# A change to a kernel

A Trainium2 kernel in raw Bass. Each change is traced through the code before it is run; then its result is given, and at the end why.

## The inputs

The reference program's inputs, by name, type and shape:

~~~text
L0_attn_hidden_states: float32 [4, 1024, 128]
L0_attn_Wq: float32 [128, 128]
L0_attn_bq: float32 [128]
L0_attn_Wk: float32 [8, 128]
L0_attn_Wv: float32 [8, 128]
L0_attn_bv: float32 [8]
L0_attn_Wo: float32 [128, 128]
L0_attn_bo: float32 [128]
L0_ffn_w_gate: int32 [384, 128]
L0_ffn_w_up: int32 [384, 128]
L0_ffn_w_down: int32 [128, 384]
L1_attn_Wq: float32 [128, 128]
L1_attn_bq: float32 [128]
L1_attn_Wk: float32 [128, 128]
L1_attn_bk: float32 [128]
L1_attn_Wv: float32 [128, 128]
L1_attn_bv: float32 [128]
L1_attn_Wo: float32 [128, 128]
L1_attn_bo: float32 [128]
L1_attn_beta: float32 [1]
L1_ffn_w_gate: int32 [384, 128]
L1_ffn_w_up: int32 [384, 128]
L1_ffn_w_down: int32 [128, 384]
~~~

## The kernel

This version passes the check below. Parts that the changes do not touch are left out, as marked.

~~~python
import numpy as np
import concourse.bass as bass
from concourse import mybir
from contextlib import ExitStack
F32 = mybir.dt.float32
BF16 = mybir.dt.bfloat16
I32 = mybir.dt.int32
ACT = mybir.ActivationFunctionType
ALU = mybir.AluOpType
AX = mybir.AxisListType
ds = bass.ds
B, T, D = 4, 1024, 128
P = 128
H0, HD = 16, 8
HID, BLK = 384, 3
NT = B * T // P
TPC = 4
CH = TPC * P
NC = B * T // CH
EPS = 1e-5
W_SCALE = float(np.float32(1.0 / 127.0))
Q_SCALE = HD ** -0.5
HG = 2
HPG = H0 // HG
PAIRS = B * HG
UNITS = 2 * PAIRS
KT = T // P
GROUPS = KT * 2
A_STEPS = TPC * HPG
AHEAD = 12
ROWS = 9 * HD
MROWS = 3
ARENA = 44 * CH
W_Q0, W_O0, W_Q1, W_K1, W_V1, W_O1, W_KV0 = range(7)
W_GATE, W_UP, W_DOWN = (7, 16), (10, 19), (13, 22)
NW = 25
def build(nc, x_in, Wq0, bq0, Wk0, Wv0, bv0, Wo0, bo0, wg0, wu0, wd0,
          Wq1, bq1, Wk1, bk1, Wv1, bv1, Wo1, bo1, beta1, wg1, wu1, wd1, out):
    ctx = ExitStack()
    with ctx:
        def sb(name, shape, dt=F32):
            return ctx.enter_context(nc.sbuf_tensor(name, shape, dt))
        def sem(name):
            return ctx.enter_context(nc.semaphore(name))
        q_scr = nc.dram_tensor("q_scr", [HD, 3, UNITS, HPG, CH], BF16, kind="Internal").ap()
        k_scr = nc.dram_tensor("k_scr", [B, HG, HD, 3, 3 * T], BF16, kind="Internal").ap()
        c_scr = nc.dram_tensor("c_scr", [PAIRS, 2, P, CH], F32, kind="Internal").ap()
        r_scr = nc.dram_tensor("r_scr", [PAIRS, 2, 4, 2, CH], F32, kind="Internal").ap()
        n_scr = nc.dram_tensor("n_scr", [PAIRS, P // HG, T], F32, kind="Internal").ap()
# ... lines 50 to 57 left out
        ones_row = sb("ones_row", [MROWS, T], BF16)
# ... lines 59 to 76 left out
        kb = sb("kb", [P, 2, T], BF16)
# ... lines 78 to 86 left out
        def carve(buffer, at):
            at = [at]
            def part(words):
                at[0] += words
                assert at[0] <= buffer.shape[-1], (at, buffer.shape)
                return buffer[:, at[0] - words:at[0]]
            return part
        part = carve(arena, 0)
        v_all = part(PAIRS * KT * 64).rearrange("p (i k s c) -> p i k s c", i=PAIRS, k=KT, s=2)
        qf = part(NC * CH).rearrange("p (c t) -> p c t", c=NC)
        nat_words = part(NW * D)
        int_words = part(18 * D)
# ... lines 99 to 103 left out
        q_parts = part(3 * CH).bitcast(BF16).rearrange("p (s n t) -> p s n t", s=2, n=3)
        y_sb = part(2 * CH).rearrange("p (s t) -> p s t", s=2)
        hid0 = nat_words[:, 0:2 * BLK * CH].rearrange("p (s n t) -> p s n t", s=2, n=BLK)
        silu0 = int_words[:, 0:2 * CH].rearrange("p (s t) -> p s t", s=2)
        up0 = part(2 * CH).rearrange("p (s t) -> p s t", s=2)
# ... lines 109 to 111 left out
        def two(n=1):
            return part(2 * n * CH).rearrange("p (s n t) -> p s n t", s=2, n=n)[:, :, 0 if n == 1 else slice(0, n), :]
        hid1, silu1, up1 = two(BLK), two(), two()
        (s_q, s_qn, s_k, s_kn, kv, kvn, c_kv, c_kvn, c_k, c_kn, p1, p2, p3, p4, attn) = (
            two() for _ in range(15))
# ... lines 117 to 122 left out
        ps = ctx.enter_context(nc.psum_tensor("ps", [P, 8, CH], F32))
        ident_ready = sem("ident_ready")
        consts_ready = sem("consts_ready")
        x_loaded = [sem(f"x_loaded{n}") for n in range(NC)]
        w_loaded = sem("w_loaded")
        wi_loaded = sem("wi_loaded")
        small_loaded = sem("small_loaded")
        stack_zeros = sem("stack_zeros")
        kb_ones = sem("kb_ones")
        wz_ready = sem("wz_ready")
        w_cast = sem("w_cast")
# ... lines 134 to 176 left out
        gu_done = [sem(f"gu_done{n}") for n in range(2)]
        gu_taken = [sem(f"gu_taken{n}") for n in range(2)]
        h_ready = [sem(f"h_ready{n}") for n in range(2)]
        y_done = [sem(f"y_done{n}") for n in range(2)]
        y_taken = sem("y_taken")
        x_added = [sem(f"x_added{n}") for n in range(2)]
        cn_loaded = sem("cn_loaded")
# ... lines 184 to 201 left out
        def wait(eng, s, count):
            if not isinstance(count, int) or count > 0:
                eng.wait_ge(s, count)
        def address(eng, *aps):
            for ap in aps:
                if not isinstance(ap.offset, int):
                    eng.compute_val(ap.offset * mybir.dt.size(ap.dtype))
        def pairs(eng, body, first, last):
            for i in range(first):
                body(i)
            with eng.Fori(first, PAIRS - last) as i:
                body(i)
            for i in range(PAIRS - last, PAIRS):
                body(i)
        def batches(eng, body):
            body(0)
            with eng.Fori(1, B - 1) as b:
                body(b)
            body(B - 1)
        def is_first(b):
            return isinstance(b, int) and b == 0
        def is_last(b):
            return isinstance(b, int) and b == B - 1
        def is_last_pair(i):
            return isinstance(i, int) and i == PAIRS - 1
        def b_bank(i, g, k):
            if is_last_pair(i) and (g > A_OVER or g == A_OVER and k >= 2):
                return (4, 5, 0, 1)[k]
            return 4 + k % 2
        @block.sync
        def _(sp):
            for c in range(NC):
                sp.dma_start(xres[:, c * TPC:(c + 1) * TPC, :],
                             x_in.rearrange("b t d -> (b t) d")[c * CH:(c + 1) * CH, :]
                             .rearrange("(n p) d -> p n d", p=P)).then_inc(x_loaded[c], 16)
            def store_k(b, g, stored):
                src = k_parts[32 * b:32 * b + HD, :, :].rearrange("p n t -> p (n t)").unsqueeze(1)
                sp.dma_start(k_scr[b, g, :, :, :], src.broadcast_to([HD, 3, 3 * T])).then_inc(stored, 16)
            def store_q(c, g):
                b, tc = divmod(c, 2)
                rows = slice(HPG * HD * g, HPG * HD * (g + 1))
                sp.wait_ge(q_step, 4 * c + 4)
                for m in range(3):
                    dst = q_scr[:, m, 2 * (HG * b + g) + tc, :, :].rearrange("d h t -> h d t")
                    sp.dma_start(dst, q_parts[rows, tc, m, :]).then_inc(q_stored[tc][g], 16)
            def stacks(q_dst, k_dst, i, par):
                q_src = q_rd[:, ds(2 * i + par, 1), :].broadcast_to([3 * HD, 3, HPG * CH])
                k_src = k_rd[ds(i, 1)].squeeze(0)
                address(sp, q_src, k_src)
                return [(q_dst[0:ROWS, par, :, :].rearrange("p h t -> p (h t)"), q_src), (k_dst[0:ROWS, par, :], k_src)]
            def load_a(i, par):
                u = 2 * i + par
                moves = stacks(qa, ka, i, par)
                wait(sp, a_scores, A_STEPS * (u - 1))
                for dst, src in moves:
                    sp.dma_start(dst, src).then_inc(a_in[par], 16)
            def load_b(i, par):
                u = 2 * i + par
                moves = stacks(qb, kb, i, par)
                moves.append((v_st[:, par, :, :, :].rearrange("p k s c -> p (k s c)"),
                              v_all[:, ds(i, 1), :, :, :].rearrange("p i k s c -> p (i k s c)")))
                wait(sp, pv_done, GROUPS * (u - 1))
                for dst, src in moves:
                    sp.dma_start(dst, src).then_inc(b_in[par], 16)
            def load_m(i, par):
                u = 2 * i + par
                sp.wait_ge(nm_step, 4 * u + 4)
                for p in range(MROWS):
                    sp.dma_start(qb[ROWS + p:ROWS + p + 1, par, :, :],
                                 nm_parts[:, par, p, :]).then_inc(m_in[par], 16)
            def store_ctx(i, par):
                dst = c_scr[ds(i, 1), par, :, :].squeeze(0)
                address(sp, dst)
                sp.wait_ge(ctx_taken, 2 * i + par + 1)
                sp.dma_start(dst, ctx_raw[:, par, :]).then_inc(ctx_stored[par], 16)
            def load_sums(p):
                src = c_scr[ds(p, 1), :, :, :]
                src = bass.AP(tensor=c_scr.tensor, offset=src.offset + 16 * CH,
                              ap=[[32 * CH, 8], [64, 16], [1, 64]])
                address(sp, src)
                for n in range(2):
                    sp.wait_ge(ctx_stored[n], 16 * (p + 1))
                sp.dma_start(sums[:, :], src).then_inc(sums_in, 16)
            def store_rsum(p):
                dst = r_scr[ds(p, 1)].squeeze(0).rearrange("u g s (a t) -> (u g s a) t", t=64)
                address(sp, dst)
                sp.wait_ge(rsum_ready, p + 1)
                sp.dma_start(dst, rsum[:, :]).then_inc(rsum_stored, 16)
            def load_ctx(p):
                moves = []
                for par in range(2):
                    for s in range(2):
                        rows = slice(32 * s, 32 * s + 32)
                        moves.append((ctx_in[rows, par, :], c_rd[ds(p, 1), par, :, 8 * s:8 * s + 8, :].squeeze(0)))
                        moves.append((rec_in[rows, par, :], r_scr[ds(p, 1), par, :, s, :].squeeze(0).unsqueeze(1)
                                      .broadcast_to([4, HD, CH])))
                address(sp, *(src for _, src in moves))
                sp.wait_ge(rsum_stored, 16 * (p + 1))
                for dst, src in moves:
                    sp.dma_start(dst, src).then_inc(ctx_loaded, 16)
            def store_ctx_n(p):
                dst = n_scr[ds(p, 1)].squeeze(0)
                address(sp, dst)
                sp.wait_ge(ctx_n_ready, p + 1)
                sp.dma_start(dst, ctx_n.rearrange("p u t -> p (u t)")).then_inc(ctx_n_stored, 16)
            sp.wait_ge(kb_ones, 32)
            sp.wait_ge(k_done, 1)
            store_k(0, 0, k_stored[0])
            store_q(0, 0)
            sp.wait_ge(k_stored[0], 16)
            sp.wait_ge(q_stored[0][0], 48)
            load_a(0, 0)
            store_q(1, 0)
            sp.wait_ge(q_stored[1][0], 48)
            load_a(0, 1)
            sp.wait_ge(v_ones, 3)
            sp.wait_ge(v_all_ready, 8)
            load_b(0, 0)
            for b in range(B):
                for g in range(HG):
                    if b or g:
                        store_k(b, g, k_stored[1])
            for c in range(2):
                store_q(c, 1)
            for c in range(2, NC):
                for g in range(HG):
                    store_q(c, g)
            load_m(0, 0)
            sp.wait_ge(k_stored[1], 16 * (B * HG - 1))
            for tc in range(2):
                for g in range(HG):
                    sp.wait_ge(q_stored[tc][g], 48 * B)
            load_a(1, 0)
            def load_cn(b):
                src = n_scr[ds(2 * b, 2)].rearrange("i r t -> (i r) t")
                if b == 0:
                    sp.wait_ge(a_scores, A_STEPS * UNITS)
                sp.wait_ge(ctx_n_stored, 16 * min(2 * b + 2, PAIRS))
                wait(sp, proj_done, 2 * b)
                sp.dma_start(cn, src).then_inc(cn_loaded, 16)
            def during(i):
                last = isinstance(i, int) and i + 1 >= PAIRS
                last2 = isinstance(i, int) and i + 2 >= PAIRS
                if not is_first(i):
                    store_ctx(i - 1, 1)
                load_b(i, 1)
                if not is_first(i):
                    load_sums(i - 1)
                if not last:
                    load_a(i + 1, 1)
                if not is_first(i):
                    store_rsum(i - 1)
                if last:
                    load_cn(0)
                load_m(i, 1)
                if not is_first(i):
                    load_ctx(i - 1)
                store_ctx(i, 0)
                if not last:
                    load_b(i + 1, 0)
                if not last2:
                    load_a(i + 2, 0)
                if not is_first(i):
                    store_ctx_n(i - 1)
                if not last:
                    load_m(i + 1, 0)
            pairs(sp, during, 1, 2)
            def store(b, tc):
                dst = out[ds(b, 1), tc * CH:(tc + 1) * CH, :].squeeze(0).rearrange("(n p) d -> p n d", p=P)
                address(sp, dst)
                sp.wait_ge(x_added[1], 2 * b + tc + 1)
                sp.dma_start(dst, result[:, tc, :, :]).then_inc(out_stored[tc], 16)
            load_cn(1)
            store_ctx(PAIRS - 1, 1)
            load_sums(PAIRS - 1)
            store_rsum(PAIRS - 1)
            load_ctx(PAIRS - 1)
            store_ctx_n(PAIRS - 1)
            for b in range(2, B + 2):
                if b < B:
                    load_cn(b)
                for tc in range(2):
                    store(b - 2, tc)
            for tc in range(2):
                sp.wait_ge(out_stored[tc], 16 * B)
        def add_y0(pool, c):
            pool.wait_ge(y_taken, c + 1)
            pool.wait_ge(x_biased, c + 1)
            tiles = xres[:, TPC * c:TPC * (c + 1), :]
            nc.gpsimd.tensor_tensor(tiles, tiles, y_sb[:, c % 2, :].rearrange("p (n d) -> p n d", d=D),
                                    ALU.add).then_inc(x_added[0], 1)
        @block.gpsimd
        def _(pool):
            nc.gpsimd.memset(ident[:, :], 0.0).then_inc(ident_ready, 1)
            pool.wait_ge(ident_ready, 1)
            nc.gpsimd.affine_select(out=ident[:, :], in_=ident[:, :], compare_op=ALU.not_equal, fill=1.0,
                                    base=0, pattern=[[-1, P]], channel_multiplier=1).then_inc(ident_ready, 1)
            nc.gpsimd.memset(ones_row[:, :], 1.0).then_inc(consts_ready, 1)
            nc.gpsimd.memset(ones[:, :], 1.0).then_inc(consts_ready, 1)
            pool.wait_ge(wz_ready, 1)
            def col(v):
                return v.rearrange("(d a) -> d a", a=1)
            pool.dma_start(bq0c, col(bq0)).then_inc(small_loaded, 16)
            for b in range(B):
# ... lines 406 to 416 left out
            nc.gpsimd.memset(v_all[:, :, :, :, :], 0.0).then_inc(v_ones, 1)
            for stack in (kb, ka, qa, qb):
                nc.gpsimd.memset(stack[:].bitcast(F32), 0.0).then_inc(stack_zeros, 1)
            pool.wait_ge(v_ones, 1)
            for s in range(2):
                nc.gpsimd.memset(v_all[:, :, :, s, 16 + s:17 + s], 1.0).then_inc(v_ones, 1)
            pool.wait_ge(small_loaded, 16 * 15)
            def bias_x(c):
                pool.wait_ge(xn_ready, TPC * (c + 1))
                tiles = xres[:, TPC * c:TPC * (c + 1), :]
                nc.gpsimd.tensor_tensor(tiles, tiles, bo_b[:, 0, :].unsqueeze(1).broadcast_to([P, TPC, D]),
                                        ALU.add).then_inc(x_biased, 1)
            def hidden(layer, c, tc, act_g, up, hid):
                wait(pool, y_done[layer], c - 1)
                for k in range(BLK):
                    n = BLK * c + k
                    slot = (BLK * tc + k) % 2
                    pool.wait_ge(gu_taken[layer], 2 * n + 2)
                    nc.gpsimd.tensor_tensor(hid[:, tc, k, :], act_g[:, slot, :], up[:, slot, :],
                                            ALU.mult).then_inc(h_ready[layer], 1)
            for c in range(NC):
                hidden(0, c, c % 2, silu0, up0, hid0)
                bias_x(c)
                if c:
                    add_y0(pool, c - 1)
            add_y0(pool, NC - 1)
            def normalise(p):
                pool.wait_ge(ctx_loaded, 128 * (p + 1))
                wait(pool, ctx_n_stored, 16 * p)
                nc.gpsimd.tensor_tensor(ctx_n, ctx_in, rec_in, ALU.mult).then_inc(ctx_n_ready, 1)
# ... lines 447 to 449 left out
            def combine(b, tc):
                c = 2 * b + tc
                n = 6 * c
                pool.wait_ge(scans, 4 * c + 4)
                wait(pool, attn_ready, c - 1)
                for a, (dst, other, runs) in enumerate(((p3, p4, (c_k, c_kn)), (p1, p2, (c_kv, c_kvn)))):
                    for d, q, run in ((dst, s_q, runs[0]), (other, s_qn, runs[1])):
                        nc.gpsimd.tensor_tensor(d[:, tc, :], q[:, tc, :], run[:, tc, :],
                                                ALU.mult).then_inc(pool_step, 1)
                    pool.wait_ge(pool_step, n + 3 * a + 2)
                    nc.gpsimd.tensor_tensor(dst[:, tc, :], dst[:, tc, :], other[:, tc, :],
                                            ALU.add).then_inc(pool_step, 1)
            def mix(b):
                for tc in range(2):
                    hidden(1, 2 * b + tc, tc, silu1, up1, hid1)
                    combine(b, tc)
            batches(pool, mix)
        @block.scalar
        def _(act):
            act.wait_ge(wz_ready, 1)
            for s, w in ((W_Q0, Wq0), (W_O0, Wo0), (W_Q1, Wq1), (W_K1, Wk1), (W_V1, Wv1), (W_O1, Wo1)):
                act.dma_start(w_nat[:, s, :], w).then_inc(w_loaded, 16)
            act.dma_start(w_nat[0:HD, W_KV0, :], Wk0).then_inc(w_loaded, 16)
            act.dma_start(w_nat[HD:2 * HD, W_KV0, :], Wv0).then_inc(w_loaded, 16)
            for n, (g, u, d) in enumerate(((wg0, wu0, wd0), (wg1, wu1, wd1))):
                at = 9 * n
                act.dma_start(w_int[:, at:at + 3, :], g.rearrange("(n p) d -> p n d", p=P)).then_inc(wi_loaded, 16)
                act.dma_start(w_int[:, at + 3:at + 6, :], u.rearrange("(n p) d -> p n d", p=P)).then_inc(wi_loaded, 16)
                act.dma_start(w_int[:, at + 6:at + 9, :], d.rearrange("p (n d) -> p n d", d=D)).then_inc(wi_loaded, 16)
            act.wait_ge(stats_step, 2 * NT + 1)
            nc.scalar.activation(rstd[:, :], vare[:, :], ACT.Sqrt).then_inc(std_ready, 1)
            act.wait_ge(consts_ready, 2)
            act.wait_ge(stack_zeros, 4)
            for par in range(2):
                act.dma_start(kb[ROWS:ROWS + MROWS, par, :], ones_row[:, :]).then_inc(kb_ones, 16)
            for g in range((NW + 3) // 4):
                n = min(4, NW - 4 * g)
                act.wait_ge(w_turned, g + 1)
                nc.scalar.copy(wT[:, 4 * g:4 * g + n, :], ps[:, g % 2, 0:n * D].rearrange("p (n d) -> p n d", d=D)
                               ).then_inc(w_ready, 1)
            def silu_and_up(layer, n, at, banks, act_g, up):
                slot = at % 2
                wait(act, h_ready[layer], n - 1)
                for r in range(2):
                    act.wait_ge(gu_done[layer], 2 * n + r + 1)
                    src = ps[:, banks[(2 * at + r) % 3], :]
                    if r == 0:
                        nc.scalar.activation(act_g[:, slot, :], src, ACT.Silu).then_inc(gu_taken[layer], 1)
                    else:
                        nc.scalar.copy(up[:, slot, :], src).then_inc(gu_taken[layer], 1)
            for c in range(NC):
                act.wait_ge(x_turned, c + 1)
                nc.scalar.copy(xnT[:, c * CH:(c + 1) * CH], ps[:, 2 + c % 2, :]).then_inc(xnT_ready, 1)
                if c % 2 and c // 2 in range(1, 1 + EARLY):
                    silu_and_up(0, c // 2 - 1, c // 2 - 1, GU0_BANKS, silu0, up0)
            act.wait_ge(small_loaded, 16 * 15)
            for h in range(2):
                act.wait_ge(kv_proj, h + 1)
                nc.scalar.activation(kvT[:, h * CH:(h + 1) * CH], ps[:, 6 + h, :], ACT.Identity,
                                     bias=kvbc).then_inc(kvT_ready, 1)
            act.wait_ge(bq_scaled, 1)
            for c in range(NC):
                act.wait_ge(q_proj, c + 1)
                nc.scalar.activation(qf[:, c, :], ps[:, c % 4, :], ACT.Identity, bias=bq0c,
                                     scale=Q_SCALE).then_inc(q_f32, 1)
            def take_y0(c):
                act.wait_ge(y_done[0], c + 1)
                wait(act, x_added[0], c - 1)
                nc.scalar.copy(y_sb[:, c % 2, :], ps[:, 6, :]).then_inc(y_taken, 1)
            for c in range(NC):
                for k in range(EARLY if c == 0 else 0, BLK):
                    silu_and_up(0, BLK * c + k, (BLK * c + k) % (2 * BLK), GU0_BANKS, silu0, up0)
                if c:
                    take_y0(c - 1)
            take_y0(NC - 1)
            nc.scalar.activation(be, be, ACT.Exp).then_inc(be_exp, 1)
            def std1(b):
                act.wait_ge(ln_step, LN_STEPS * b + bt + 1)
                nc.scalar.activation(rstd[:, 0:bt], vare[:, 0:bt], ACT.Sqrt).then_inc(std1_ready, 1)
            def take_xnT1(b):
                for n in range(2):
                    act.wait_ge(x1_turned, 2 * b + n + 1)
                    nc.scalar.copy(xnT[:, n * CH:(n + 1) * CH], ps[:, 3 - n, :]).then_inc(xnT1_ready, 1)
            def take_ctx(i, par):
                u = 2 * i + par
                act.wait_ge(pv_done, GROUPS * (u + 1))
                wait(act, ctx_stored[par], 16 * i)
                nc.scalar.copy(ctx_raw[:, par, :], ps[:, 6 + par, :]).then_inc(ctx_taken, 1)
            def exps(i):
                for g in range(2 * GROUPS):
                    n = 2 * GROUPS * i + g
                    if g == 1 and not (isinstance(i, int) and i == 0):
                        take_ctx(i - 1, 1)
                    if g == GROUPS + 1:
                        take_ctx(i, 0)
                    wait(act, pv_done, n - 1)
                    for k in range(4):
                        act.wait_ge(b_scores, 4 * n + k + 1)
                        nc.scalar.activation(probs[:, g % 2, k, :], ps[:, b_bank(i, g, k), :],
                                             ACT.Exp).then_inc(exp_done, 1)
                    if is_last_pair(i) and g == STD_AT:
                        std1(0)
                    if is_last_pair(i) and g == TURN_AT:
                        take_xnT1(0)
            pairs(act, exps, 1, 1)
            take_ctx(PAIRS - 1, 1)
            def mix(b):
                for tc in range(2):
# ... lines 558 to 568 left out
                    nc.scalar.activation(s_kn[:, tc, :], ps[:, 1, :], ACT.Sigmoid, bias=nk_bias,
                                         scale=nbe).then_inc(sig_ready, 1)
                    if tc == 1 and not is_last(b):
                        std1(b + 1)
                    for k in range(BLK):
                        silu_and_up(1, BLK * c + k, BLK * tc + k, GU1_BANKS, silu1, up1)
                if not is_last(b):
                    take_xnT1(b + 1)
            batches(act, mix)
        @block.vector
        def _(dve):
            nc.vector.memset(w_nat[:, W_KV0, :], 0.0)
            nc.vector.memset(cols[:, :], 0.0).then_inc(wz_ready, 1)
            def invert_std(r, v, t, s, n):
                nc.vector.reciprocal(r, r).then_inc(s, 1)
                dve.wait_ge(s, n + 1)
                nc.vector.tensor_tensor(t, r, r, ALU.mult).then_inc(s, 1)
                dve.wait_ge(s, n + 2)
                nc.vector.scalar_tensor_tensor(out=t, in0=t, scalar=-0.5, in1=v, op0=ALU.mult,
                                               op1=ALU.mult).then_inc(s, 1)
                dve.wait_ge(s, n + 3)
                nc.vector.scalar_tensor_tensor(out=r, in0=t, scalar=1.5, in1=r, op0=ALU.add,
                                               op1=ALU.mult).then_inc(s, 1)
                dve.wait_ge(s, n + 4)
# ... lines 593 to 626 left out
            def split_q(c):
                s = c % 2
                dve.wait_ge(q_f32, c + 1)
                for g in range(HG):
                    wait(dve, q_stored[s][g], 48 * (c // 2))
                nc.vector.tensor_copy(q_parts[:, s, 0, :], qf[:, c, :]).then_inc(q_step, 1)
                dve.wait_ge(q_step, 4 * c + 1)
                nc.vector.tensor_tensor(q_rest[:, s, :], qf[:, c, :], q_parts[:, s, 0, :],
                                        ALU.subtract).then_inc(q_step, 1)
                dve.wait_ge(q_step, 4 * c + 2)
                nc.vector.tensor_copy(q_parts[:, s, 1, :], q_rest[:, s, :]).then_inc(q_step, 1)
                dve.wait_ge(q_step, 4 * c + 3)
                nc.vector.tensor_tensor(q_parts[:, s, 2, :], q_rest[:, s, :], q_parts[:, s, 1, :],
                                        ALU.subtract).then_inc(q_step, 1)
# ... lines 641 to 650 left out
            def max_step(a, pos):
                par, s = divmod(pos, A_STEPS)
                tt, h = divmod(s, HPG)
                dve.wait_ge(a_scores, a + 1)
                slot = 2 * (pos % 2)
                nc.vector.tensor_reduce(negmax[:, par, h, tt:tt + 1], ps[:, slot:slot + 2, :], AX.XY,
                                        ALU.max, negate=True).then_inc(max_taken, 1)
            def split_max(i, par, step):
                u = 2 * i + par
                src = ps[0:32, 6 + par, 0:P]
                parts = nm_parts[:, par, :, :]
                if step == 0:
                    wait(dve, m_in[par], 48 * i)
                    dve.wait_ge(negmax_turned, u + 1)
                    nc.vector.tensor_copy(parts[:, 0, :], src).then_inc(nm_step, 1)
                    return
                dve.wait_ge(nm_step, 4 * u + step)
                if step == 1:
                    nc.vector.tensor_tensor(nm_rest[:, :], src, parts[:, 0, :], ALU.subtract).then_inc(nm_step, 1)
                if step == 2:
                    nc.vector.tensor_copy(parts[:, 1, :], nm_rest[:, :]).then_inc(nm_step, 1)
                if step == 3:
                    nc.vector.tensor_tensor(parts[:, 2, :], nm_rest[:, :], parts[:, 1, :],
                                            ALU.subtract).then_inc(nm_step, 1)
            for a in range(START_A):
                max_step(a, a)
                if 0 <= a - TURN_MAX_FIRST - 1 < 4:
                    split_max(0, 0, a - TURN_MAX_FIRST - 1)
                if a % 4 == 1 and a // 4 + 2 < NC:
                    split_q(a // 4 + 2)
            def invert_sums(p):
                dve.wait_ge(sums_in, 16 * (p + 1))
                wait(dve, rsum_stored, 16 * p)
                nc.vector.reciprocal(rsum[:, :], sums[:, :]).then_inc(rsum_ready, 1)
            def maxima(i):
                for g in range(2 * GROUPS):
                    for r in range(2):
                        x = START_A + 2 * g + r
                        a = 2 * A_STEPS * i + x
                        if not (isinstance(a, int) and a >= UNITS * A_STEPS):
                            max_step(a, x % (2 * A_STEPS))
                        par, step = divmod(2 * (g - TURN_MAX) + r, 2 * GROUPS)
                        if 0 <= step < 4 and not (par and is_last_pair(i)):
                            split_max(i + par, 1 - par, step)
                    if g == 9 and not is_first(i):
                        invert_sums(i - 1)
            pairs(dve, maxima, 1, 1)
# ... lines 698 to 707 left out
            def add_proj(b, n):
                if n == 0:
                    wait(dve, xn1_ready, bt * b)
                    wait(dve, x1_biased, 2 * b)
                dve.wait_ge(proj_done, 2 * b + n + 1)
                nc.vector.tensor_tensor(x1[:, TPC * n:TPC * n + TPC, :], xres[:, ds(bt * b + TPC * n, TPC), :],
                                        ps[:, 3, :].rearrange("p (n d) -> p n d", d=D),
                                        ALU.add).then_inc(proj_added, 1)
# ... lines 716 to 728 left out
            def normalise(b):
                dve.wait_ge(std1_ready, b + 1)
                invert_std(rstd[:, 0:bt], vare[:, 0:bt], tmp32[:, 0:bt], ln_step, LN_STEPS * b + bt + 1)
                wait(dve, x1_turned, 2 * b)
                for t in range(bt):
                    nc.vector.tensor_scalar(xn1[:, t, :], x1[:, t, :], mv1[:, t, 0:1], rstd[:, t:t + 1],
                                            ALU.subtract, ALU.mult).then_inc(xn1_ready, 1)
            def linear_attention(b, tc):
# ... lines 737 to 746 left out
                for dst, k in ((c_kv, kv), (c_kvn, kvn), (c_k, s_k), (c_kn, s_kn)):
                    start = 0.0 if tc == 0 else dst[:, 0, CH - 1:CH]
                    nc.vector.tensor_tensor_scan(dst[:, tc, :], ones[:, :], k[:, tc, :], start,
                                                 ALU.mult, ALU.add).then_inc(scans, 1)
            def divide(b, tc):
                c = 2 * b + tc
                dve.wait_ge(pool_step, 6 * c + 3)
                nc.vector.reciprocal(p4[:, tc, :], p3[:, tc, :]).then_inc(rden_ready, 1)
                dve.wait_ge(pool_step, 6 * c + 6)
                wait(dve, y_done[1], c - 1)
                dve.wait_ge(rden_ready, c + 1)
                nc.vector.tensor_tensor(attn[:, tc, :], p1[:, tc, :], p4[:, tc, :], ALU.mult).then_inc(attn_ready, 1)
            def add_y1(tc, b):
                wait(dve, out_stored[tc], 16 * b)
                dve.wait_ge(x1_biased, 2 * b + 2)
                dve.wait_ge(y_done[1], 2 * b + tc + 1)
                nc.vector.tensor_tensor(result[:, tc, :, :], xres[:, ds(bt * b + TPC * tc, TPC), :],
                                        ps[:, 7, :].rearrange("p (n d) -> p n d", d=D),
                                        ALU.add).then_inc(x_added[1], 1)
# ... lines 766 to 770 left out
            def mix(b):
                if not is_last(b):
                    add_proj(b + 1, 0)
                linear_attention(b, 0)
                if not is_first(b):
                    divide(b - 1, 1)
                    add_y1(0, b - 1)
                if not is_last(b):
                    add_proj(b + 1, 1)
                    statistics(b + 1)
                linear_attention(b, 1)
                if not is_last(b):
                    normalise(b + 1)
                divide(b, 0)
                if not is_first(b):
                    add_y1(1, b - 1)
            batches(dve, mix)
            divide(B - 1, 1)
            for tc in range(2):
                add_y1(tc, B - 1)
        @block.tensor
        def _(pe):
            def turn(dst, src):
                return nc.tensor.transpose(dst, src, ident[:, :])
            pe.wait_ge(ident_ready, 2)
            pe.wait_ge(w_loaded, 16 * 8)
            pe.wait_ge(wz_ready, 1)
            for g in range((NW + 3) // 4):
                if g == 1:
                    pe.wait_ge(w_cast, 1)
                wait(pe, w_ready, g - 1)
                for n in range(4 * g, min(4 * g + 4, NW)):
                    last = turn(ps[:, g % 2, (n % 4) * D:(n % 4 + 1) * D], w_nat[:, n, :])
                last.then_inc(w_turned, 1)
            def gate_or_up(layer, n, at, bank, rhs):
                k, r = at // 2 % BLK, at % 2
                wait(pe, gu_taken[layer], n - 2)
                nc.tensor.matmul(ps[:, bank, :], wT[:, (W_GATE, W_UP)[r][layer] + k, :], rhs,
                                 start=True, stop=True).then_inc(gu_done[layer], 1)
            def swiglu0(n):
                c, r = divmod(n, 2 * BLK + TPC)
                if r < 2 * BLK and c < NC:
                    n = 2 * BLK * c + r
                    if n == 2 * EARLY:
                        pe.wait_ge(v_all_ready, 8)
                    gate_or_up(0, n, n % (4 * BLK), GU0_BANKS[n % 3], xnT[:, c * CH:(c + 1) * CH])
                elif r >= 2 * BLK and c > 0:
                    t = r - 2 * BLK
                    if t == 0:
                        pe.wait_ge(h_ready[0], BLK * c)
                        wait(pe, y_taken, c - 1)
                    for k in range(BLK):
                        last = nc.tensor.matmul(ps[:, 6, t * D:(t + 1) * D], hid0[:, (c - 1) % 2, k, t * P:(t + 1) * P],
                                                wT[:, W_DOWN[0] + k, :], start=(k == 0), stop=(k == BLK - 1))
                    if t == TPC - 1:
                        last.then_inc(y_done[0], 1)
            for c in range(NC):
                pe.wait_ge(xn_ready, TPC * (c + 1))
                wait(pe, xnT_ready, c - 1)
                for n in range(TPC):
                    last = turn(ps[:, 2 + c % 2, n * P:(n + 1) * P], xn[:, TPC * c + n, :])
                last.then_inc(x_turned, 1)
                if 2 <= c < 2 + 2 * EARLY:
                    if c == 2:
                        pe.wait_ge(w_ready, 4)
                        pe.wait_ge(xnT_ready, 1)
                    swiglu0(c - 2)
            pe.wait_ge(w_ready, (NW + 3) // 4)
            pe.wait_ge(xnT_ready, NC)
            pe.wait_ge(gu_taken[0], 2 * EARLY)
            for h in range(2):
                for b in range(B):
                    last = nc.tensor.matmul(ps[32 * b:32 * b + 32, 6 + h, :], wT[:, W_KV0, 0:32],
                                            xnT[:, b * T + h * CH:b * T + (h + 1) * CH], start=True, stop=True)
                last.then_inc(kv_proj, 1)
            for c in range(NC):
                wait(pe, q_f32, c - 3)
                nc.tensor.matmul(ps[:, c % 4, :], wT[:, W_Q0, :], xnT[:, c * CH:(c + 1) * CH],
                                 start=True, stop=True).then_inc(q_proj, 1)
                if c == 3:
                    pe.wait_ge(kvT_ready, 2)
                    for h in range(2):
                        for n in range(4):
                            k = 4 * h + n
                            last = turn(ps[:, 6 + h, n * P:(n + 1) * P], kvT[:, k * P:(k + 1) * P])
                        last.then_inc(v_turned, 1)
            pieces = (NC + 1) * (2 * BLK + TPC)
            def project_ctx(b, n):
                if n == 0:
                    pe.wait_ge(cn_loaded, 16 * (b + 1))
                    wait(pe, xnT1_ready, 2 * b)
                else:
                    pe.wait_ge(proj_added, 2 * b + 1)
                for t in range(TPC):
                    last = nc.tensor.matmul(ps[:, 3, t * D:(t + 1) * D],
                                            cn[:, n * CH + t * P:n * CH + (t + 1) * P], wT[:, W_O0, :],
                                            start=True, stop=True)
                last.then_inc(proj_done, 1)
            def turn_xn1(b, n):
                pe.wait_ge(xn1_ready, bt * b + TPC * (n + 1))
                if n == 0:
                    pe.wait_ge(proj_added, 2 * b + 2)
                else:
                    wait(pe, kv_ready, 4 * b)
                for t in range(TPC):
                    last = turn(ps[:, 3 - n, t * P:(t + 1) * P], xn1[:, n * TPC + t, :])
                last.then_inc(x1_turned, 1)
            def a_step(a, pos, loads):
                par, s = divmod(pos, A_STEPS)
                tt, h = divmod(s, HPG)
                if s == 0:
                    pe.wait_ge(a_in[par], A_LOADS * (loads + 1))
                wait(pe, max_taken, a - 1)
                for half in range(2):
                    last = nc.tensor.matmul(ps[:, 2 * (pos % 2) + half, :], qa[:, par, h, tt * P:(tt + 1) * P],
                                            ka[:, par, half * CH:(half + 1) * CH], start=True, stop=True)
                last.then_inc(a_scores, 1)
            def turn_max(i, par):
                u = 2 * i + par
                pe.wait_ge(max_taken, A_STEPS * (u + 1))
                if is_first(u):
                    pe.wait_ge(y_taken, NC)
                wait(pe, ctx_taken, u - 1)
                turn(ps[0:32, 6 + par, 0:P], negmax[:, par, :, :].rearrange("p h t -> p (h t)")
                     ).then_inc(negmax_turned, 1)
            def b_pair(i, g, k2):
                n = 2 * GROUPS * i + g
                par, u_g = divmod(g, GROUPS)
                kt, slot = divmod(u_g, 2)
                if u_g == 0 and k2 == 0:
                    pe.wait_ge(b_in[par], B_LOADS * (i + 1))
                    pe.wait_ge(m_in[par], 48 * (i + 1))
                for j in range(2):
                    k = 2 * k2 + j
                    if is_last_pair(i) and (g > A_OVER or g == A_OVER and k2 == 1):
                        if g == A_OVER and j == 0:
                            pe.wait_ge(max_taken, A_STEPS * UNITS)
                        else:
                            wait(pe, exp_done, 4 * n + k - 3)
                    else:
                        wait(pe, exp_done, 4 * n + k - 1)
                    nc.tensor.matmul(ps[:, b_bank(i, g, k), :], kb[:, par, kt * P:(kt + 1) * P],
                                     qb[:, par, 4 * slot + 2 * k2 + j, :], start=True, stop=True
                                     ).then_inc(b_scores, 1)
            def pv(i, g):
                n = 2 * GROUPS * i + g
                par, u_g = divmod(g, GROUPS)
                kt, slot = divmod(u_g, 2)
                pe.wait_ge(exp_done, 4 * n + 4)
                if u_g == 0:
                    pe.wait_ge(nm_step, 4 * (2 * i + par) + 4)
                for q in range(4):
                    last = nc.tensor.matmul(ps[32 * q:32 * q + 32, 6 + par, :], v_st[:, par, kt, slot, :],
                                            probs[:, g % 2, q, :], start=(u_g == 0), stop=(u_g == GROUPS - 1))
                last.then_inc(pv_done, 1)
            for n in range(2 * EARLY, PIECES_FIRST):
                swiglu0(n)
            done = PIECES_FIRST
            pe.wait_ge(q_f32, NC)
            for a in range(START_A):
                a_step(a, a, 0)
                upto = PIECES_FIRST + (pieces - PIECES_FIRST) * (a + 1) // PIECES_STEPS
                for n in range(done, min(upto, pieces)):
                    swiglu0(n)
                done = max(done, upto)
                if a == TURN_MAX_FIRST:
                    turn_max(0, 0)
            pe.wait_ge(kb_ones, 32)
            pe.wait_ge(gu_taken[0], 2 * BLK * NC)
            def main(i):
                for g in range(2 * GROUPS):
                    b_pair(i, g, 0)
                    if g > 0:
                        pv(i, g - 1)
                    elif not (isinstance(i, int) and i == 0):
                        pv(i - 1, 2 * GROUPS - 1)
                    b_pair(i, g, 1)
                    if g == TURN_MAX:
                        turn_max(i, 1)
                    if g == GROUPS + TURN_MAX and not is_last_pair(i):
                        turn_max(i + 1, 0)
                    if is_last_pair(i) and g in (PROJECT_AT, PROJECT_AT + 2):
                        project_ctx(0, (g - PROJECT_AT) // 2)
                    if is_last_pair(i) and g == TURN_AT:
                        for n in range(2):
                            turn_xn1(0, n)
                    for r in range(2):
                        x = START_A + 2 * g + r
                        a = 2 * A_STEPS * i + x
                        if isinstance(a, int) and a >= UNITS * A_STEPS:
                            continue
                        a_step(a, x % (2 * A_STEPS), i + 1)
            pairs(pe, main, 1, 1)
            pv(PAIRS - 1, 2 * GROUPS - 1)
            def qkv(b, tc):
                c = 2 * b + tc
                rhs = xnT[:, tc * CH:(tc + 1) * CH]
                if tc == 0:
                    pe.wait_ge(xnT1_ready, 2 * b + 2)
                if not is_first(c):
                    pe.wait_ge(sig_ready, 4 * c - 2)
                nc.tensor.matmul(ps[:, 0, :], wT[:, W_Q1, :], rhs, start=True, stop=True).then_inc(qk1_done, 1)
                wait(pe, sig_ready, 4 * c)
                nc.tensor.matmul(ps[:, 1, :], wT[:, W_K1, :], rhs, start=True, stop=True).then_inc(qk1_done, 1)
                wait(pe, kv_ready, 2 * c)
                nc.tensor.matmul(ps[:, 2, :], wT[:, W_V1, :], rhs, start=True, stop=True).then_inc(v1_done, 1)
            def gates_and_ups(b, tc):
                for r in range(2 * BLK):
                    at = 2 * BLK * tc + r
                    gate_or_up(1, 4 * BLK * b + at, at, GU1_BANKS[at % 3], xnT[:, tc * CH:(tc + 1) * CH])
            def project(b, tc):
                c = 2 * b + tc
                pe.wait_ge(h_ready[1], BLK * (c + 1))
                pe.wait_ge(attn_ready, c + 1)
                wait(pe, x_added[1], c)
                for n in range(TPC):
                    dst = ps[:, 7, n * D:(n + 1) * D]
                    for k in range(BLK):
                        nc.tensor.matmul(dst, hid1[:, tc, k, n * P:(n + 1) * P], wT[:, W_DOWN[1] + k, :],
                                         start=(k == 0), stop=False)
                    last = nc.tensor.matmul(dst, attn[:, tc, n * P:(n + 1) * P], wT[:, W_O1, :],
                                            start=False, stop=True)
                last.then_inc(y_done[1], 1)
            pe.wait_ge(ctx_taken, UNITS)
            pe.wait_ge(wdiff_ready, 6)
            def mix(b):
                qkv(b, 0)
                if not is_last(b):
                    project_ctx(b + 1, 0)
                if not is_first(b):
                    project(b - 1, 0)
                gates_and_ups(b, 0)
                if not is_last(b):
                    project_ctx(b + 1, 1)
                qkv(b, 1)
                if not is_first(b):
                    project(b - 1, 1)
                gates_and_ups(b, 1)
                if not is_last(b):
                    for n in range(2):
                        turn_xn1(b + 1, n)
            batches(pe, mix)
            for tc in range(2):
                project(B - 1, tc)
A_LOADS, B_LOADS = 16 * 2, 16 * 3
TURN_MAX_FIRST = A_STEPS + 2
START_A = A_STEPS + AHEAD
EARLY = 2
PIECES_STEPS = 32
PIECES_FIRST = 20
GU0_BANKS, GU1_BANKS = (4, 5, 7), (4, 5, 6)
TURN_MAX = 11
A_OVER = 11
PROJECT_AT, STD_AT, TURN_AT = 13, 17, 21
LN_STEPS = 2 * TPC + 1 + 4
_INS = ['L0_attn_hidden_states', 'L0_attn_Wq', 'L0_attn_bq', 'L0_attn_Wk', 'L0_attn_Wv', 'L0_attn_bv',
        'L0_attn_Wo', 'L0_attn_bo', 'L0_ffn_w_gate', 'L0_ffn_w_up', 'L0_ffn_w_down', 'L1_attn_Wq',
        'L1_attn_bq', 'L1_attn_Wk', 'L1_attn_bk', 'L1_attn_Wv', 'L1_attn_bv', 'L1_attn_Wo', 'L1_attn_bo',
        'L1_attn_beta', 'L1_ffn_w_gate', 'L1_ffn_w_up', 'L1_ffn_w_down']
def kernel(**inputs):
    import numpy as _np
    import concourse.bacc as _bacc
    from concourse import mybir as _mybir
    from concourse.bass_utils import run_bass_kernel_spmd as _run
    nc = _bacc.Bacc("TRN2", target_bir_lowering=False, num_devices=1)
    arrays, args = {}, []
    for name in _INS:
        a = _np.ascontiguousarray(inputs[name])
        arrays[f"in_{name}_dram"] = a
        args.append(nc.dram_tensor(f"in_{name}_dram", a.shape, _mybir.dt.from_np(a.dtype), kind="ExternalInput").ap())
    args.append(nc.dram_tensor("out_0_dram", (B, T, D), F32, kind="ExternalOutput").ap())
    build(nc, *args)
    r = _run(nc, [arrays], core_ids=[0])
    return r.results[0]["out_0_dram"]
~~~

## The check

Each version is built for the chip and then run in the instruction-level simulator with its race detector on. The run must end, and the outputs must be finite and agree with the reference within bounds. A version can fail by a data race, a semaphore race, a deadlock, NaN or inf, wrong values, a read of memory that it has not written, or a refusal by the build. The simulator fills memory that was never written with NaN and refuses most reads of bytes that still belong to an earlier tile.

## Change 1, to the kernel above

~~~diff
--- before.py
+++ after.py
@@ -305,6 +305,10 @@
                 sp.wait_ge(ctx_n_ready, p + 1)
                 sp.dma_start(dst, ctx_n.rearrange("p u t -> p (u t)")).then_inc(ctx_n_stored, 16)
             sp.wait_ge(kb_ones, 32)
+            sp.wait_ge(consts_ready, 2)
+            sp.wait_ge(stack_zeros, 4)
+            for par in range(2):
+                sp.dma_start(kb[ROWS:ROWS + MROWS, par, :], ones_row[:, :]).then_inc(kb_ones, 16)
             sp.wait_ge(k_done, 1)
             store_k(0, 0, k_stored[0])
             store_q(0, 0)
@@ -478,10 +482,6 @@
                 act.dma_start(w_int[:, at + 6:at + 9, :], d.rearrange("p (n d) -> p n d", d=D)).then_inc(wi_loaded, 16)
             act.wait_ge(stats_step, 2 * NT + 1)
             nc.scalar.activation(rstd[:, :], vare[:, :], ACT.Sqrt).then_inc(std_ready, 1)
-            act.wait_ge(consts_ready, 2)
-            act.wait_ge(stack_zeros, 4)
-            for par in range(2):
-                act.dma_start(kb[ROWS:ROWS + MROWS, par, :], ones_row[:, :]).then_inc(kb_ones, 16)
             for g in range((NW + 3) // 4):
                 n = min(4, NW - 4 * g)
                 act.wait_ge(w_turned, g + 1)
@@ -1017,7 +1017,7 @@
 START_A = A_STEPS + AHEAD
 EARLY = 2
 PIECES_STEPS = 32
-PIECES_FIRST = 20
+PIECES_FIRST = 14
 GU0_BANKS, GU1_BANKS = (4, 5, 7), (4, 5, 6)
 TURN_MAX = 11
 A_OVER = 11
~~~

### Trace

1. The hunks, in order.
 - Hunk 1 (sync block): after `sp.wait_ge(kb_ones, 32)`, adds waits on `consts_ready` 2 and `stack_zeros` 4. It then adds two DMAs from `ones_row` into `kb[ROWS:ROWS + MROWS, par, :]`, each adding 16 to `kb_ones`.
 - Hunk 2 (scalar block): removes those two waits and two DMAs, which stood between the `Sqrt` activation and the `wT` copies.
 - Hunk 3: `PIECES_FIRST` goes from 20 to 14. It sets how many `swiglu0` pieces the tensor queue issues before the first `a_step`, and how the rest are spread.

2. Hunk 1, operands. `ROWS` = 72 and `MROWS` = 3, so the destination is partitions 72..74 of `kb`, 1024 bf16 elements each. The source `ones_row` is `[3, 1024]` bf16. Both sides have the same shape and dtype, and dim 0 alone selects partitions. The Trainium skill (DMA: Bandwidth & Descriptors) allows a plain copy from the SP queue; a cast or an accumulate would need the GpSimd queue. The operands are legal.

3. Hunk 1, sources. `ones_row` is written by `nc.gpsimd.memset(ones_row[:, :], 1.0).then_inc(consts_ready, 1)`, and `ones` gives the second increment. `kb` is zeroed in the loop over `(kb, ka, qa, qb)`, which raises `stack_zeros` to 4. Both added waits name full counts, so the data would be ready for the DMAs once the queue got to them.

4. Does the sync queue get to them? Its order is now: eight `x_in` loads on `x_loaded[c]`, which carry no wait; `sp.wait_ge(kb_ones, 32)`; `sp.wait_ge(consts_ready, 2)`; `sp.wait_ge(stack_zeros, 4)`; DMA par 0 (+16); DMA par 1 (+16). The wait for 32 stands in front of both DMAs on the same instruction stream.
 - Before the change, the 32 came from the scalar queue: par 0 brought 16, par 1 brought 32. Hunk 2 deletes both.
 - In the printed code the other uses of `kb_ones` are its declaration and `pe.wait_ge(kb_ones, 32)` before `main`. Neither increments it.
 - The semaphore therefore holds 0 when the sync stream reaches its wait. Nothing issued earlier can raise it, and the DMAs that would raise it are issued only after the wait passes. The queue waits on itself.

5. Could a left-out line supply the increments? The printed passing version reached exactly 32 from the two DMAs, and both consumers ask for exactly 32. No printed line gives another source.

6. How far do the others get? `store_k(0, 0, ...)`, `store_q(0, 0)` and `load_a(0, 0)` all follow the blocked wait, so `a_in[0]` stays 0. On the tensor queue `a_step(0, 0, 0)` has s = 0 and needs `pe.wait_ge(a_in[par], A_LOADS * (loads + 1))`, that is 32. It stops there. The vector queue's `max_step(0, 0)` needs `a_scores` at 1 and stops too. The x loads precede the stall, so normalisation and the weight turns still run; they cannot release the sync queue.

7. Hunk 2, the waits that went. The scalar engine no longer waits for `consts_ready` 2 and `stack_zeros` 4. Do its next instructions need them? It next writes `wT` from PSUM banks 0 and 1 under `w_turned`, then `xnT` under `x_turned`, and `silu0`/`up0` under `gu_done`. Neither `ones_row` nor the four stacks appear there. Its first read of a DMA-loaded constant, `kvbc`, still stands behind `act.wait_ge(small_loaded, 16 * 15)`. The printed lines show no access left uncovered; the placement of the buffers in left-out lines cannot be traced.

8. Hunk 3, numbers. `pieces` = 9 * 10 = 90. The direct loop is now `range(4, 14)`. For a = 0, `upto` = 14 + 76 // 32 = 16, so pieces 14 and 15 follow the first `a_step`. For a = 15, `upto` = 14 + 38 = 52. For a = 31 it is 14 + 76 = 90, so all pieces are issued before `main`, as `START_A` = 44 exceeds 32.
 - Do pieces issued later need different guards? Piece 14 is c = 1, r = 4, so n = 10 and the bank is `GU0_BANKS[1]` = 5, guarded by `gu_taken[0]` at 8. Piece 16 is c = 1, t = 0, and waits for `h_ready[0]` at 3. The piece order and waits are unchanged, and `a_step` uses banks 0..3 against 4, 5, 6 and 7 here. No bank meets another through this shift.

9. Weighing. The blocked `sp.wait_ge(kb_ones, 32)` is independent of timing: its two producers are behind it on its own stream. Hunk 3 and the removed scalar waits show no fault that would come sooner. The forecast is a hang, with the sync engine at its first wait and the tensor and vector engines starved after it.

Verdict before the run: it deadlocks (chance of passing: 2 in 100).

### Result

The version deadlocked.

~~~text
DeadlockException: Deadlock detected!
simulate(): machine quiescent with 47 timeline(s) still parked — deadlock:
  core 0 I-2738: parked on SemWait { wait: SyncWait { sync_type: semaphore, id: 152, ant_name: Some("a_scores"), wait_mode: sem_ge_imm, wait_value: Some(1), wait_reg: None }, receive_overhead_ns: 7 }
  core 0 I-3931: parked on SemWait { wait: SyncWait { sync_type: semaphore, id: 146, ant_name: Some("a_in0"), wait_mode: sem_ge_imm, wait_value: Some(32), wait_reg: None }, receive_overhead_ns: 29 }
[cut]
~~~

## Trying a fix

Step 4 found this fault. The shown `a_scores` wait for 1 is step 6's vector `max_step`, and the `a_in0` wait for 32 its tensor `a_step`; the sync queue's own line is cut. The repair must issue both `kb_ones` DMAs before that wait.

~~~diff
--- before.py
+++ after.py
@@ -305,9 +305,9 @@
                 sp.wait_ge(ctx_n_ready, p + 1)
                 sp.dma_start(dst, ctx_n.rearrange("p u t -> p (u t)")).then_inc(ctx_n_stored, 16)
-            sp.wait_ge(kb_ones, 32)
             sp.wait_ge(consts_ready, 2)
             sp.wait_ge(stack_zeros, 4)
             for par in range(2):
                 sp.dma_start(kb[ROWS:ROWS + MROWS, par, :], ones_row[:, :]).then_inc(kb_ones, 16)
+            sp.wait_ge(kb_ones, 32)
             sp.wait_ge(k_done, 1)
             store_k(0, 0, k_stored[0])
~~~

The DMAs now need only the GpSimd memsets and bring `kb_ones` to 32 before the sync wait. Keeping that wait leaves `load_a` and `load_b` behind the zeroing and the ones rows. `PIECES_FIRST` = 14 preserves piece order and still ends all 90 before `turn_max(0, 0)` at a = 34. The remaining risk is an ordering in left-out lines that likely rested on the removed scalar waits; it looks small. Chance of passing: 90 in 100.

The patched version passed the check.

The run confirms that the hang is gone and that all three hunks now pass together; no run tested hunk 3 alone, and the patched version was not run on a chip. The patch cures the fault and keeps the whole change. `store_k` and `store_q` do not touch `kb`, so the wait could also stand just before `load_a(0, 0)`. The doubt about left-out lines in the try was a guess, which the pass did not bear out.

## Why change 1 failed

The rule comes from the code: a stream reaches its instructions in order, so a wait cannot be met by a DMA issued only after it. In the kernel before the change the same wait on the sync stream was safe, because the scalar stream issued the DMAs. A chip run would hang too (not run): the Trainium skill (Debugging Trainium Hangs) lists an unsatisfiable set of semaphore waits as a usual cause of hangs.

The trace in hindsight. The forecast was right, and step 4 decided it. The recounts hold: 90 pieces, `upto` of 16, 52 and 90, piece 14 at n = 10 on bank 5, and `START_A` = 44. Step 5's claim about increments rests partly on left-out lines, and the hang fits it; step 7 left the placement of buffers there open. The hang left the pieces of step 8 from 14 on untested. The patched version keeps both the removal of the scalar waits and `PIECES_FIRST` of 14, and its pass agrees with steps 7 and 8.

To carry over. When a DMA is moved to another engine's stream, check that any wait already there on the DMA's completion semaphore comes after the moved DMA, unless increments that do not themselves stand behind that wait still supply the count it asks for.
